# A change to a kernel

A Trainium2 kernel in raw Bass. Each change is traced through the code before it is run; then its result is given, and at the end why.

## The inputs

From the reference program:

~~~python
kernel_name = 'mk_conv_seq_d2_conv_nchw96_r4_490bd8'
~~~

The reference program's inputs, by name, type and shape:

~~~text
x: float32 [4, 24, 64, 64]
L0_conv_rpb_table: float32 [225, 3]
L0_conv_qkv_w: float32 [72, 24]
L0_conv_qkv_b: float32 [72]
L0_conv_proj_w: float32 [24, 24]
L0_conv_proj_b: float32 [24]
L0_conv_norm1_g: float32 [24]
L0_conv_norm1_b: float32 [24]
L0_conv_norm2_g: float32 [24]
L0_conv_norm2_b: float32 [24]
L0_conv_pin_w: float32 [126, 24]
L0_conv_dw_w: float32 [126, 1, 3, 3]
L0_conv_pout_w: float32 [24, 63]
L1_conv_w1: float32 [24, 24]
L1_conv_b1: float32 [24]
L1_conv_g1: float32 [24]
L1_conv_be1: float32 [24]
L1_conv_m1: float32 [24]
L1_conv_v1: float32 [24]
L1_conv_wg: float32 [48, 48]
L1_conv_bg: float32 [48]
L1_conv_gg: float32 [48]
L1_conv_beg: float32 [48]
L1_conv_mg: float32 [48]
L1_conv_vg: float32 [48]
L1_conv_w2: float32 [24, 48]
L1_conv_b2: float32 [24]
L1_conv_g2: float32 [24]
L1_conv_be2: float32 [24]
L1_conv_m2: float32 [24]
L1_conv_v2: float32 [24]
L1_conv_wf1: float32 [96, 24]
L1_conv_bf1: float32 [96]
L1_conv_wf2: float32 [24, 96]
L1_conv_bf2: float32 [24]
~~~

## The kernel

This version passes the check below. Parts that the changes do not touch are left out, as marked.

~~~python
from contextlib import ExitStack
import concourse.bass as bass
from concourse import mybir
F32 = mybir.dt.float32
F32R = mybir.dt.float32r
ALU = mybir.AluOpType
ACT = mybir.ActivationFunctionType
AX = mybir.AxisListType
B, C, H, W = 4, 24, 64, 64
NT = H * W
WS, SHIFT = 8, 4
NH, HD = 3, 8
HID = 63
BC = B * C
G2 = 2 * C
F4 = 4 * C
CH = 512
NCH = NT // CH
WT = WS * WS
NREG = 4
# ... lines 21 to 26 stand in the diff
PACK = {
    "eye": (128, 128), "wq": (KX, 128), "wk": (KX, 128), "wv": (KX, BC), "scales": (128, 4),
# ... lines 29 to 35 stand in the diff
PACK_AT, _at = {}, 0
for _name, (_r, _c) in PACK.items():
    PACK_AT[_name] = _at
    _at += _c
# ... lines 40 to 50 stand in the diff
        def sem(name):
            return ctx.enter_context(nc.semaphore(name))
        psum = ctx.enter_context(nc.psum_tensor("psum", [128, 8 * 512], F32))
        def bank(n, cols=512):
            return psum[:, 512 * n:512 * n + cols]
        pk = sb(ctx, "pk", [128, PACK_W])
        x1 = sb(ctx, "x1", [BC, H, W])
        small = sb(ctx, "small", [128, 16])
        wca = sb(ctx, "wca", [C * TA, 128])
        wcb = sb(ctx, "wcb", [C * TB, 128])
        sta = sb(ctx, "sta", [C * TA, 2, NT])
        stb = sb(ctx, "stb", [C * TB, 2, NT])
        def wt(name, c0=0, c1=None):
            r, c = PACK[name]
            a = PACK_AT[name]
            return pk[0:r, a + c0:a + (c if c1 is None else c1)]
        def vec(n):
            return wt("vecs", n, n + 1)
        stacked = [sta[0:BC, 0, :], stb[0:BC, 0, :]]
        att = ExitStack()
        xin = sb(att, "xin", [KX, NT])
        xtok = sb(att, "xtok", [128, NCH, GR * C])
        biasr = sb(att, "biasr", [128, 2, 2, NH * WT], F32R)
        posr = sb(att, "posr", [128, 128], F32R)
        cen = sb(att, "cen", [128, 2, GR, C])
        cen2 = sb(att, "cen2", [128, 2, GR, C])
        sqr = sb(att, "sqr", [128, 2, GR, C])
        sums = sb(att, "sums", [128, 2, GR])
        squares = sb(att, "squares", [128, 2, GR])
        var = sb(att, "var", [128, 2, GR])
        rstd = sb(att, "rstd", [128, 2, GR])
# ... lines 82 to 88 stand in the diff
        val = sb(att, "val", [128, 2, WS // 2, 2, 3, VW])
        diff = sb(att, "diff", [128, 2, 2, 2 * NH * WT])
        mx = sb(att, "mx", [128, 2, 2 * NH])
        pt = sb(att, "pt", [128, 2, 768])
        rz = sb(att, "rz", [128, 2, 12, 2])
        ot = sb(att, "ot", [128, 2, 2, 12, 16])
        mt = sb(att, "mt", [BC + 1, CH])
        x1s = sb(att, "x1s", [BC, 2, 8, W])
        att.close()
        late = ExitStack()
        gated = sb(late, "gated", [128, 2, NT])
        gel = sb(late, "gel", [64, 4, CH])
        x2 = sb(late, "x2", [BC, NT])
        hmin = sb(late, "hmin", [BC, 2, W])
        hpart = sb(late, "hpart", [BC, 2, 2, W])
        wmin = sb(late, "wmin", [BC, H, 2])
        near = sb(late, "near", [BC, 2, 8, W])
# ... lines 106 to 111 left out
        first_x_in, x_in, channels_in, rows_in = (sem(n) for n in ("first_x_in", "x_in", "channels_in", "rows_in"))
        first_in, bias_in, weights_in = sem("first_in"), sem("bias_in"), sem("weights_in")
        zeroed = sem("zeroed")
        bias_high, bias_ready = sem("bias_high"), sem("bias_ready")
        roots_ready, folding, folded = sem("roots_ready"), sem("folding"), sem("folded")
        shift_made, shift_ready = sem("shift_made"), sem("shift_ready")
        sum_ready, cen_ready, sqr_ready, ssq_ready, var_ready, rstd_ready, xhat_ready, xs_turned, xs_ready = (
            sem(n) for n in ("sum_ready", "cen_ready", "sqr_ready", "ssq_ready", "var_ready", "rstd_ready",
                             "xhat_ready", "xs_turned", "xs_ready"))
        rows_ready = sem("rows_ready")
# ... lines 122 to 127 stand in the diff
        q_made, k_made, stq_ready, kmv_ready = (sem(n) for n in ("q_made", "k_made", "stq_ready", "kmv_ready"))
        v0_made, v1_made, val_ready = sem("v0_made"), sem("v1_made"), sem("val_ready")
        scores_made, max_ready, diff_ready, turned, probs_ready, mixed = (
# ... lines 131 to 137 stand in the diff
        hpart_ready, hmin_ready = sem("hpart_ready"), sem("hmin_ready")
        near_ready, xj_ready, wg_made, gg_ready = (
            sem(n) for n in ("near_ready", "xj_ready", "wg_made", "gg_ready"))
        w2_made, x3_ready, wf1_made, gf_ready, wf2_made, yo_ready = (
            sem(n) for n in ("w2_made", "x3_ready", "wf1_made", "gf_ready", "wf2_made", "yo_ready"))
# ... lines 143 to 149 stand in the diff
            if isinstance(count, int) and count <= 0:
                return
# ... lines 152 to 171 stand in the diff
            tokens = xtok[:, :, :].rearrange("p m n -> p (m n)")
            two = 2 * GR * C
            p0, p1, p2, p3 = PACK_LOADS
            sp.dma_start(tokens[:, 0:two], xt[:, 0:two]).then_inc(first_x_in, 16)
            sp.dma_start(pk[:, p0:p1], pack[:, p0:p1]).then_inc(first_in, 16)
            sp.dma_start(xin[BC:KX, :], feat).then_inc(rows_in, 16)
            sp.dma_start(pk[:, p1:p2], pack[:, p1:p2]).then_inc(bias_in, 16)
# ... lines 179 to 216 stand in the diff
                for p in range(2):
                    own, other = slice(G2 * p, G2 * p + G2), slice(G2 * (1 - p), G2 * (1 - p) + G2)
                    sp.dma_start(chunk(stacked[p], c)[other], xj[own, c % 2, :]).then_inc(xj_in[c % 2], 16)
            place_xj(1)
            for c in range(NCH):
                if c + 2 < NCH:
                    place_xj(c + 2)
                sp.wait_ge(yo_ready, c + 1)
                sp.dma_start(out_rows[:, c * CH:(c + 1) * CH], yo[:, c % 2, :]).then_inc(stored[c % 2], 16)
            for par in range(2):
                sp.wait_ge(stored[par], 16 * NCH // 2)
        @block.gpsimd
# ... lines 229 to 236 stand in the diff
            for x in range(2):
                l = g.memset(blocks[64 * x:64 * x + 64, :, 2 * 2 * HD + x:2 * 2 * HD + x + 1], 1.0)
            l.then_inc(zeroed, 1)
            pool.wait_ge(zeroed, 2)
# ... lines 241 to 258 stand in the diff
                if isinstance(m, int) and m == 0:
                    g.tensor_copy(x1[:, H - SHIFT:H, :], x1s[:, par, 0:SHIFT])
                    g.tensor_copy(x1[:, 0:8 - SHIFT, :], x1s[:, par, SHIFT:8]).then_inc(x1_ready, 1)
                else:
# ... lines 263 to 272 stand in the diff
                if first:
                    root(0, m + 3, var_ready, rstd_ready)
                if second:
                    second_norm(i - 1, par)
                if before:
                    keep_x1(m - 1, 1 - par)
            step(0, 0, before=False, second=False)
            step(0, 1, second=False)
            with pool.Fori(1, 3) as i:
                step(i, 0)
                step(i, 1)
# ... lines 284 to 291 stand in the diff
                if isinstance(c, int) and c == 2:
                    pool.wait_ge(wg_made, 2)
                else:
                    wait(pool, xj_in[par], 32 * (i - 1 + par))
                g.tensor_tensor(xj[:, par, :], chunk(stacked[0], c), near[:, par].rearrange("p r w -> p (r w)"),
                                ALU.subtract).then_inc(xj_ready, 1)
            sub_near(0, 1)
            sub_near(1, 0)
# ... lines 300 to 304 left out
        def _(pe):
            mm = nc.tensor.matmul
            def make_qk(m, par):
# ... lines 308 to 310 left out
                mm(bank(6), wt("wq"), xs[:, par, :], start=True, stop=True).then_inc(q_made, 1)
                mm(bank(7), wt("wk"), xs[:, par, :], start=True, stop=True).then_inc(k_made, 1)
            def make_v(m, par):
                for odd, (free, made) in enumerate(((stq_ready, v0_made), (kmv_ready, v1_made))):
                    pe.wait_ge(free, m + 1)
                    for w in range(WS // 2):
                        t0 = (2 * w + odd) * WT
                        l = mm(bank(6 + odd)[0:WT, BC * w:BC * w + BC], xs[:, par, t0:t0 + WT], wt("wv"),
                               start=True, stop=True)
                    l.then_inc(made, 1)
            def turn_xhat(m):
                pe.wait_ge(xhat_ready, m + 1)
                for k in range(TOK):
                    l = nc.tensor.transpose(bank(7)[0:BC, 128 * k:128 * k + 128], xhat[:, k, :], wt("eye"))
# ... lines 325 to 333 stand in the diff
                n = WS * m + w
                if w == 0:
                    pe.wait_ge(stq_ready, m + 1)
                    pe.wait_ge(kmv_ready, m + 1)
                wait(pe, diff_ready, n - 1)
                s = bank(w % 2, 2 * NH * WT)
                mm(s, posr[:, :], biasr[:, w % 2].rearrange("k p n -> k (p n)"), start=True, stop=True)
                for p in range(2):
# ... lines 342 to 345 left out
            def turn(t, w0):
                pe.wait_ge(diff_ready, 2 * (t + 1))
                wait(pe, probs_ready, t)
                for p in range(2):
                    for k in range(3):
                        at = 384 * p + 128 * k
                        l = nc.tensor.transpose(psum[:, 1024 + at:1024 + at + 128],
                                                diff[:, (w0 // 2) % 2, p, 128 * k:128 * k + 128], wt("eye"))
                l.then_inc(turned, 1)
            def mix(m, l, par):
# ... lines 356 to 361 left out
                o = bank(4 + l // 2)
                for p in range(2):
                    for k in range(3):
                        at, src = VW * (6 * (l % 2) + 3 * p + k), 384 * p + 128 * k
                        x = mm(o[:, at:at + VW], pt[:, l % 2, src:src + 128], val[:, par, l, p, k, :],
                               start=True, stop=True)
                x.then_inc(mixed, 1)
            def turn_out(m, par):
                pe.wait_ge(ot_ready, 2 * m + 2)
                flat = ot[:, par].rearrange("k a n c -> k (a n c)")
                for k in range(4):
                    l = nc.tensor.transpose(bank(6)[0:BC, 128 * k:128 * k + 128], flat[:, BC * k:BC * k + BC],
                                            wt("eye"))
                l.then_inc(out_turned, 1)
            def project(m):
                pe.wait_ge(mt_ready, m + 1)
                src = mt[:, :].rearrange("k (t j q) -> k j t q", j=2, q=WT)
                dst = bank(6)[0:BC].rearrange("k (t e q) -> k e t q", e=2, q=WT)
                for e in range(2):
                    for j in range(2):
                        at = BC * (2 * e + j)
                        l = mm(dst[:, e], wt("wproj", at, at + BC), src[:, j], start=(j == 0), stop=(j == 1))
# ... lines 384 to 441 left out
            pe.wait_ge(folded, 1)
            pe.wait_ge(cen2_ready, 8)
            def gated_out(n):
                pe.wait_ge(gated_ready, (B - 1) * NCH + n + 1)
                wait(pe, x2_ready, n - 1)
                for p in range(2):
                    l = mm(bank(4 + n % 2)[0:BC], wt("pout", BC * p, BC * p + BC), chunk(gated[:, p, :], n),
                           start=(p == 0), stop=(p == 1))
                l.then_inc(pout_made, 1)
            def first_product(n):
                pe.wait_ge(x2_ready, n + 1)
                wait(pe, h_doubled, n - 1)
                mm(bank(6 + n % 2)[0:BC], wt("w1"), chunk(x2, n), start=True, stop=True).then_inc(w1_made, 1)
            for b in range(B):
                pe.wait_ge(edged, b + 1)
                for c in range(NCH):
                    u = NCH * b + c
                    wait(pe, gated_ready, u - 3)
                    mm(bank(u % 4), wca[:, :], chunk(sta[:, b % 2], c), start=True, stop=False)
                    mm(bank(u % 4), wcb[:, :], chunk(stb[:, b % 2], c), start=False, stop=True)\
                        .then_inc(conv_made, 1)
                    if b == B - 1 and c >= 1:
                        gated_out(c - 1)
                    if b == B - 1 and c >= 2:
                        first_product(c - 2)
            gated_out(NCH - 1)
            first_product(NCH - 2)
            first_product(NCH - 1)
            def grapher_in_first():
                for p in range(2):
                    mm(bank(p)[0:BC], wt("wgh", BC * p, BC * p + BC), chunk(stacked[0], 0), start=True, stop=False)
                pe.wait_ge(xj_ready, 1)
                for p in range(2):
                    mm(bank(p)[0:BC], wt("wgx", BC * p, BC * p + BC), xj[:, 0, :], start=False, stop=True)\
                        .then_inc(wg_made, 1)
            def grapher_in(i, par):
                pe.wait_ge(xj_in[par], 32 * (i + par))
                wait(pe, gg_ready, 2 * (2 * i + par))
                for p in range(2):
                    mm(bank(p)[0:BC], wt("wg", BC * p, BC * p + BC), chunk(stacked[p], 2 * i + par),
                       start=True, stop=True).then_inc(wg_made, 1)
            def grapher_out(c, par):
                wait(pe, x3_ready, c)
                for p in range(2):
                    pe.wait_ge(gg_ready, 2 * c + p + 1)
                    l = mm(bank(2)[0:BC], wt("w2", BC * p, BC * p + BC), gg[:, par, p, :],
                           start=(p == 0), stop=(p == 1))
                l.then_inc(w2_made, 1)
            def mlp_in(c, par):
                pe.wait_ge(x3_ready, c + 1)
                wait(pe, gf_ready, 3 * c)
                for f in range(3):
                    mm(bank(3 + f), wt("wf1", 128 * f, 128 * f + 128), x3[:, par, :], start=True, stop=True)\
                        .then_inc(wf1_made, 1)
            def mlp_out(c, par):
                wait(pe, yo_ready, c)
                for f in range(3):
                    pe.wait_ge(gf_ready, 3 * c + f + 1)
                    l = mm(bank(6)[0:BC], wt("wf2", BC * f, BC * f + BC), gf[:, par, f, :],
                           start=(f == 0), stop=(f == 2))
                l.then_inc(wf2_made, 1)
            for f in range(3):
                l = mm(bank(3)[:, f:f + 1], wt("wf1", 128 * f, 128 * f + 128), col(T2), start=True, stop=True)
            l.then_inc(shift_made, 1)
            grapher_in_first()
            pe.wait_ge(h_doubled, NCH)
# ... lines 508 to 523 left out
        def _(act):
            a = nc.scalar.activation
            def square(k, m, par, centred, done):
# ... lines 527 to 529 left out
                a(sqr[:, k], (cen2 if k else cen)[:, par], ACT.Square).then_inc(done, 1)
            def take_xs(m, par):
                act.wait_ge(xs_turned, m + 1)
                wait(act, v1_made, m - 1)
                a(xs[0:BC, par, :], bank(7)[0:BC], ACT.Identity, bias=vec(V_N1B), scale=vec(V_N1G))\
                    .then_inc(xs_ready, 1)
            def take_qk(m, par):
                act.wait_ge(q_made, m + 1)
                wait(act, scores_made, WS * (m - 1))
                for b in range(B):
                    rows = slice(32 * b, 32 * b + 32)
                    l = a(stq[rows, par, b // 2, :, 64 * (b % 2):64 * (b % 2) + 64],
                          bank(6)[rows].rearrange("p (w t) -> p w t", t=WT), ACT.Copy,
                          scale=wt("scales", 3, 4)[rows])
                l.then_inc(stq_ready, 1)
                act.wait_ge(k_made, m + 1)
                for i in range(NH):
                    base = kmv[:, par, 0, i, :]
                    dst = bass.AP(base.tensor, base.offset, [
                        base.ap[0], [2 * NH * WT, WS // 2], [NH * WT + (NH - 1 - 2 * i) * WT, 2], [1, WT]])
                    l = a(dst, bank(7).rearrange("p (w e t) -> p w e t", e=2, t=WT), ACT.Copy,
                          scale=wt("scales", i, i + 1))
                l.then_inc(kmv_ready, 1)
            def take_v(m, par):
# ... lines 554 to 556 left out
                for k, halves in enumerate(PLACES):
                    for x, (odd, i) in enumerate(halves):
                        v = bank(6 + odd)[0:WT, 0:4 * BC].rearrange("k (x j c) -> k x j c", j=2, c=C)
                        dst = val[64 * x:64 * x + 64, par, :, :, k, 0:4 * HD]\
                            .rearrange("k t p (j c) -> k (t p) j c", j=2)[:, :, :, HD * x:HD * x + HD]
                        l = a(dst, v[:, :, :, HD * i:HD * i + HD], ACT.Copy)
                l.then_inc(val_ready, 1)
            def take_out(m):
                act.wait_ge(out_turned, m + 1)
                wait(act, projected, m)
                a(mt[0:BC, :], bank(6)[0:BC], ACT.Copy).then_inc(mt_ready, 1)
# ... lines 568 to 571 left out
            def attend(m, par, coming=True, after=True, before=True, second=True):
                for l in range(4):
# ... lines 574 to 582 left out
                    if l == 2 and before:
                        take_out(m - 1)
# ... lines 585 to 592 left out
            a(col(R1), vec(V_V1), ACT.Sqrt, bias=vec(V_BNEPS))
            a(col(R2), vec(V_V2), ACT.Sqrt, bias=vec(V_BNEPS))
            a(col(RG), wt("vecs_g", 4, 5), ACT.Sqrt, bias=vec(V_BNEPS)).then_inc(roots_ready, 1)
            take_xs(0, 0)
            act.wait_ge(zeroed, 2)
            take_qk(0, 0)
            take_v(0, 0)
            take_xs(1, 1)
            exps(0, 0)
            attend(0, 0, before=False, second=False)
            attend(1, 1, second=False)
            with act.Fori(1, 3) as i:
                attend(2 * i, 0)
# ... lines 606 to 617 stand in the diff
                    a(chunk(x, n), bank(6 + n % 2)[0:BC], ACT.Identity, bias=col(T1), scale=col(S1)).then_inc(done, 1)
            act.wait_ge(folded, 1)
            for u in range(B * NCH):
                act.wait_ge(conv_made, u + 1)
                wait(act, gated_ready, u - 3)
                a(gel[:, u % 4, :], bank(u % 4)[0:64], ACT.Gelu).then_inc(gelu_ready, 1)
                c = u - (B - 1) * NCH
                if c >= 2:
                    normed(c - 2)
            normed(NCH - 2)
            normed(NCH - 1)
            def gelu_g(c, par):
                wait(act, w2_made, c - 1)
                for p in range(2):
                    act.wait_ge(wg_made, 2 * c + p + 1)
                    a(gg[:, par, p, :], bank(p)[0:BC], ACT.Gelu, bias=col(TG), scale=col(SG)).then_inc(gg_ready, 1)
            def gelu_f(c, par):
                wait(act, wf2_made, c - 1)
                for f in range(3):
                    act.wait_ge(wf1_made, 3 * c + f + 1)
                    a(gf[:, par, f, :], bank(3 + f), ACT.Gelu, bias=small[:, BF + f:BF + f + 1]).then_inc(gf_ready, 1)
# ... lines 639 to 651 left out
        def _(dve):
            v = nc.vector
            def centre(k, m, par):
                if k == 0:
                    src = (xtok[:, m, :] if isinstance(m, int) else xtok[:, bass.ds(m, 1), :].rearrange(
# ... lines 657 to 659 left out
                    summed, done, dst = sum_ready, cen_ready, cen[:, par]
                else:
                    src = bank(7)[:, 0:TOK * BC].rearrange("p (g c) -> p g c", c=C)
                    dve.wait_ge(x1_turned, m + 1)
                    if isinstance(m, int) and m >= 5:
                        dve.wait_ge(y_ready, m - 1)
                    summed, done, dst = sum2_ready, cen2_ready, cen2[:, par]
                v.tensor_reduce(sums[:, k, :], src, AX.X, ALU.add).then_inc(summed, 1)
                dve.wait_ge(summed, m + 1)
                v.scalar_tensor_tensor(dst, sums[:, k, :].unsqueeze(2).to_broadcast([128, GR, C]), -1.0 / C, src,
                                       ALU.mult, ALU.add).then_inc(done, 1)
            def variance(k, m):
                squared_, summed, done = ((sqr_ready, ssq_ready, var_ready), (sqr2_ready, ssq2_ready, var2_ready))[k]
                dve.wait_ge(squared_, m + 1)
                v.tensor_reduce(squares[:, k, :], sqr[:, k], AX.X, ALU.add).then_inc(summed, 1)
                dve.wait_ge(summed, m + 1)
                v.tensor_scalar(var[:, k, :], squares[:, k, :], 1.0 / C, LN_EPS, ALU.mult, ALU.add).then_inc(done, 1)
            def normalise(k, m, par):
                deviation = rstd[:, k, :].unsqueeze(2).to_broadcast([128, GR, C])
                if k == 0:
                    dve.wait_ge(rstd_ready, m + 1)
                    wait(dve, xs_turned, m)
                    v.tensor_tensor(xhat[:, :, :].rearrange("p k (b c) -> p (k b) c", c=C), cen[:, par],
                                    deviation, ALU.mult).then_inc(xhat_ready, 1)
                else:
                    dve.wait_ge(rstd2_ready, m + 1)
                    dve.wait_ge(gained_ready, m + 1)
                    v.tensor_tensor(cen2[:, par], gained[:, :, :], deviation, ALU.mult).then_inc(norm2_ready, 1)
            def subtract_max(m, w0):
                def by_head(w):
                    return bank(w % 2, 2 * NH * WT).rearrange("p (g k) -> p g k", k=WT)
# ... lines 691 to 694 left out
                for w in (w0, w0 + 1):
                    dve.wait_ge(max_ready, WS * m + w + 1)
                    dst = diff[:, (w0 // 2) % 2, :, NH * WT * (w % 2):NH * WT * (w % 2 + 1)]
                    v.tensor_tensor(dst.rearrange("p i (h k) -> p i h k", k=WT),
                                    by_head(w).rearrange("p (i h) k -> p i h k", i=2),
                                    mx[:, w % 2, :].rearrange("p (i h) -> p i h", i=2).unsqueeze(3)
                                    .to_broadcast([128, 2, NH, WT]), ALU.subtract).then_inc(diff_ready, 1)
            def divide(m, half, par):
                g = 2 * m + half
                dve.wait_ge(mixed, 2 * g + 2)
                o = bank(4 + half, 12 * VW).rearrange("p (n c) -> p n c", c=VW)
                v.reciprocal(rz[:, half], o[:, :, 4 * HD:4 * HD + 2]).then_inc(rz_ready, 1)
                dve.wait_ge(rz_ready, g + 1)
                wait(dve, out_turned, m - 1)
                for j in range(2):
                    rows = slice(64 * j, 64 * j + 64)
                    l = v.tensor_tensor(ot[rows, par, half].rearrange("p n (x d) -> p n x d", d=HD),
                                        o[rows, :, 2 * HD * j:2 * HD * j + 2 * HD]
                                        .rearrange("p n (x d) -> p n x d", d=HD),
                                        rz[rows, half].unsqueeze(3).to_broadcast([64, 12, 2, HD]), ALU.mult)
                l.then_inc(ot_ready, 1)
            def residual(m, par):
                dve.wait_ge(projected, m + 1)
                if isinstance(m, int) and m >= 5:
                    dve.wait_ge(x1_ready, m - 1)
                src = bank(6)[0:BC].rearrange("p (w r s) -> p w r s", r=WS, s=WS)
                add = chunk(xin[0:BC], m).rearrange("p (w r s) -> p w r s", r=WS, s=WS)
                dst = x1s[:, par]
                cut = WS - SHIFT
                v.tensor_tensor(dst[:, :, SHIFT:W - cut].rearrange("p r (w s) -> p w r s", s=WS),
                                src[:, 0:WS - 1], add[:, 0:WS - 1], ALU.add)
                v.tensor_tensor(dst[:, :, W - cut:W], src[:, WS - 1, :, 0:cut], add[:, WS - 1, :, 0:cut], ALU.add)
                v.tensor_tensor(dst[:, :, 0:SHIFT], src[:, WS - 1, :, cut:], add[:, WS - 1, :, cut:], ALU.add)\
# ... lines 728 to 731 left out
            def attend(m, par, coming=True, after=True, before=True, second=True):
# ... lines 733 to 746 left out
                if coming:
                    normalise(0, m + 2, par)
# ... lines 749 to 757 left out
                if second:
                    normalise(1, m - 2, par)
# ... lines 760 to 768 left out
            v.tensor_copy(posr[:, :], wt("posi"))
            places = [(odd, p, WT * i, WT * (NH - 1 - i if odd else i))
                      for odd in range(2) for i in range(NH) for p in range(2)]
            for odd, p, src, at in places:
                l = v.tensor_copy(biasr[0:WT, odd, p, at:at + WT], wt("rpb", src, src + WT))
            l.then_inc(bias_high, 1)
            normalise(0, 0, 0)
            variance(0, 1)
            dve.wait_ge(bias_high, 1)
            for odd, p, src, at in places:
                l = v.tensor_tensor(biasr[64:128, odd, p, at:at + WT], wt("rpb", src, src + WT),
                                    biasr[0:WT, odd, p, at:at + WT].bitcast(F32), ALU.subtract)
            l.then_inc(bias_ready, 1)
            normalise(0, 1, 1)
# ... lines 783 to 789 left out
            v.reciprocal(small[0:BC, R1:RG + 1], small[0:BC, R1:RG + 1]).then_inc(folding, 1)
            dve.wait_ge(folding, 1)
            norms = ((S1, R1, vec(V_G1), vec(V_B1), vec(V_M1), vec(V_BE1), T1),
                     (S2, R2, vec(V_G2), vec(V_B2), vec(V_M2), vec(V_BE2), T2),
                     (SG, RG, wt("vecs_g", 1, 2), wt("vecs_g", 0, 1), wt("vecs_g", 3, 4), wt("vecs_g", 2, 3), TG))
            for s, r, gain, b0, mean, beta, t in norms:
                v.tensor_tensor(col(s), col(r), gain, ALU.mult)
                l = v.tensor_tensor(col(t), b0, mean, ALU.subtract)
            l.then_inc(folding, 1)
# ... lines 799 to 806 stand in the diff
                attend(2 * i + 1, 1)
            attend(6, 0, coming=False)
            attend(7, 1, coming=False, after=False)
            centre(1, 6, 0)
            variance(1, 6)
            residual(7, 1)
# ... lines 813 to 822 stand in the diff
                        l = v.tensor_scalar(image[:, :, w:w + 1], image[:, :, w:w + 1],
                                            wt("edge", 2 * n + side, 2 * n + side + 1)[0:rows], None, ALU.mult)
                l.then_inc(edged, 1)
            def row_minima(n):
                v.tensor_reduce(wmin[:, 8 * n:8 * n + 8, :],
                                chunk(stacked[0], n).rearrange("p (r x q) -> p r q x", q=2, x=W // 2), AX.X, ALU.min)
            def parity_minima(n):
                dve.wait_ge(h_ready, n + 1)
                here = chunk(stacked[0], n)
                part = hmin if n == 0 else hpart[:, n % 2]
                v.tensor_reduce(part[:, :, :], here.rearrange("p (r q w) -> p q w r", q=2, w=W), AX.X, ALU.min)\
                    .then_inc(hpart_ready, 1)
                if n < NCH - 3:
# ... lines 836 to 840 left out
            def nearest(c, par):
                wait(dve, xj_ready, c - 1)
                for q in range(2):
                    wm = wmin[:, bass.ts(c, 8), :].rearrange("p (r q) x -> p q r x", q=2)[:, q]
                    v.tensor_tensor(near[:, par].rearrange("p (r q) (w x) -> p q r w x", q=2, x=2)[:, q],
                                    hmin[:, q, :].rearrange("p (w x) -> p w x", x=2).unsqueeze(1)
                                    .to_broadcast([BC, 4, W // 2, 2]),
                                    wm.unsqueeze(2).to_broadcast([BC, 4, W // 2, 2]), ALU.min)\
                        .then_inc(near_ready, 1)
            def second_residual(n):
                dve.wait_ge(pout_made, n + 1)
                v.tensor_tensor(chunk(x2, n), bank(4 + n % 2)[0:BC],
                                x1[:, 8 * n:8 * n + 8, :].rearrange("p r w -> p (r w)"), ALU.add)\
                    .then_inc(x2_ready, 1)
            edges(0)
            for b in range(B):
                for c in range(NCH):
                    u = NCH * b + c
                    if c == NCH // 2 and b + 1 < B:
                        edges(b + 1)
                    dve.wait_ge(gelu_ready, u + 1)
                    v.tensor_tensor(gated[64 * (b % 2):64 * (b % 2) + 64, b // 2, c * CH:(c + 1) * CH],
                                    bank(u % 4)[64:128], gel[:, u % 4, :], ALU.mult).then_inc(gated_ready, 1)
                    if b == B - 1 and c >= 1:
                        second_residual(c - 1)
                    if b == B - 1 and c >= 3:
                        parity_minima(c - 3)
            second_residual(NCH - 1)
            parity_minima(NCH - 3)
            parity_minima(NCH - 2)
            parity_minima(NCH - 1)
# ... lines 872 to 876 left out
            for n in range(NCH - 3, NCH):
                row_minima(n)
            dve.wait_ge(shift_made, 1)
            v.tensor_tensor(small[:, BF:BF + 3], bank(3)[:, 0:3], wt("bf1"), ALU.add).then_inc(shift_ready, 1)
            def add_shortcut(c, par):
                dve.wait_ge(w2_made, c + 1)
                wait(dve, wf1_made, c - 1)
                v.scalar_tensor_tensor(x3[:, par, :], bank(2)[0:BC], col(S2), chunk(x2, c), ALU.mult, ALU.add)\
                    .then_inc(x3_ready, 1)
            def finish(i, par):
                dve.wait_ge(wf2_made, 2 * i + par + 1)
                wait(dve, stored[par], 16 * i)
                v.tensor_scalar(yo[:, par, :], bank(6)[0:BC], vec(V_BF2), None, ALU.add).then_inc(yo_ready, 1)
# ... lines 890 to 902 left out
    return nc
def lay_out(a):
    import numpy as np
    f = np.float32
    img, half = np.arange(B), np.arange(2)
    def blocks(w, rows=None, cols=None):
        o, n = w.shape
        m = np.zeros((B * n, B * o), f)
# ... lines 911 to 916 stand in the diff
    last_col = np.arange(W) >= W - SHIFT
    region = (2 * np.roll(last_row, WS)[:, None] + last_col[None, :]).reshape(H // WS, WS, W // WS, WS)
    region = region.transpose(0, 2, 1, 3).reshape(NT)
    feat = np.zeros((1 + NREG, NT), f)
    feat[0] = 1.0
    for r in range(NREG):
        feat[1 + r] = region == r
    qkv_w, qkv_b = a["L0_conv_qkv_w"], a["L0_conv_qkv_b"]
    p = {n: np.zeros(shape, f) for n, shape in PACK.items()}
    for b in range(B):
        rows = slice(C * b, C * b + C)
        p["wq"][rows, 32 * b:32 * b + C] = qkv_w[0:C].T
        p["wk"][rows, 32 * b:32 * b + C] = qkv_w[C:2 * C].T
        p["wv"][rows, rows] = qkv_w[2 * C:].T
        p["wq"][BC, 32 * b:32 * b + C] = qkv_b[0:C]
        p["wk"][BC, 32 * b:32 * b + C] = qkv_b[C:2 * C]
        p["wv"][BC, rows] = qkv_b[2 * C:]
# ... lines 934 to 942 left out
        for y, (odd, i) in enumerate(place for halves in PLACES for place in halves):
            at, to = 2 * C * pair + HD * y, BC * (2 * odd + j) + C * b
            p["wproj"][at:at + HD, to:to + C] = a["L0_conv_proj_w"][:, HD * i:HD * i + HD].T
        for odd in range(2):
            p["wproj"][BC, 2 * BC * odd + C * b:2 * BC * odd + C * b + C] = a["L0_conv_proj_b"]
        p["pout"][64 * j:64 * j + HID, BC * pair + C * b:BC * pair + C * b + C] = a["L0_conv_pout_w"].T
        cols = slice(BC * pair + G2 * j, BC * pair + G2 * j + G2)
        p["wgh"][rows, cols] = a["L1_conv_wg"][:, 0:C].T
        p["wgx"][rows, cols] = a["L1_conv_wg"][:, C:].T
        other = slice(G2 * (1 - pair) + C * j, G2 * (1 - pair) + C * j + C)
        p["wg"][rows, cols] = a["L1_conv_wg"][:, 0:C].T
        p["wg"][other, cols] = a["L1_conv_wg"][:, C:].T
        p["w2"][G2 * j:G2 * j + G2, BC * pair + C * b:BC * pair + C * b + C] = a["L1_conv_w2"].T
        p["wf1"][rows, F4 * b:F4 * b + F4] = a["L1_conv_wf1"].T
    y, z = np.divmod(np.arange(WT), WS)
    at = (y[:, None] - y[None, :] + WS - 1) * (2 * WS - 1) + z[:, None] - z[None, :] + WS - 1
    p["rpb"][:] = a["L0_conv_rpb_table"][at].transpose(0, 2, 1).reshape(WT, NH * WT)
# ... lines 960 to 963 left out
                   "L1_conv_be2", "L1_conv_m2", "L1_conv_v2", "L1_conv_bf2"]
    for n, name in enumerate(per_channel):
        p["vecs"][:, n] = np.tile(a[name], B)
    p["gain2"][:], p["shift2"][:] = a["L0_conv_norm2_g"], a["L0_conv_norm2_b"]
    p["vecs"][:, V_BNEPS] = BN_EPS
    for n, name in enumerate(["bg", "gg", "beg", "mg", "vg"]):
        p["vecs_g"][:, n] = np.tile(a["L1_conv_" + name], 2)
    p["bf1"][:] = np.tile(a["L1_conv_bf1"], B).reshape(3, 128).T
# ... lines 972 to 988 stand in the diff
    tokens = x.reshape(BC, NT // 128, 128).transpose(2, 1, 0).reshape(128, -1)
    return {"xw": np.ascontiguousarray(x), "xt": np.ascontiguousarray(tokens), "feat": feat, "pack": pack}
def kernel(**inputs):
    import numpy as np
    import concourse.bacc as bacc
    from concourse.bass_utils import run_bass_kernel_spmd
    arrays = lay_out({name: np.asarray(value) for name, value in inputs.items()})
    nc = bacc.Bacc("TRN2", target_bir_lowering=False, num_devices=1)
    args = [nc.dram_tensor(n, v.shape, F32, kind="ExternalInput").ap() for n, v in arrays.items()]
    out = nc.dram_tensor("out", (B, C, H, W), F32, kind="ExternalOutput").ap()
    build(nc, *args, out)
    return run_bass_kernel_spmd(nc, [arrays], core_ids=[0]).results[0]["out"]
~~~

## The check

Each version is built for the chip and then run in the instruction-level simulator with its race detector on. The run must end, and the outputs must be finite and agree with the reference within bounds. A version can fail by a data race, a semaphore race, a deadlock, NaN or inf, wrong values, a read of memory that it has not written, or a refusal by the build. The simulator fills memory that was never written with NaN and refuses most reads of bytes that still belong to an earlier tile. The race detector takes semaphore waits and drains, with what follows from them, as order. Queue order serves between TensorE's matmuls and transposes, except in the row-tile case below; on another engine it does not order a compute instruction's write after an earlier compute instruction's read, whatever the distance. It also counts as data races, when nothing orders them, two engines on one PSUM bank and 32-partition quadrant, reads included; two matmuls from different row tiles of one tiling mode into one bank and quadrant; and two Pool instructions in which different Q7 cores both read or both write the same 16 partitions, the cores being counted from each operand's start partition. A wait on an engine's compute instruction covers its earlier compute instructions. Most reads of SBUF or PSUM bytes last written under another tensor's name are refused, padding included.

## Change 1, to the kernel above

~~~diff
--- before.py
+++ after.py
@@ -21,6 +21,7 @@
 KX = BC + 1 + NREG
 TOK = CH // 128
 GR = TOK * B
+TAP_RUNS = (((0, 0, 3), (3, 3, 2)), ((0, 6, 3), (3, 5, 1)))
 TA, TB = 5, 4
 MASKED = -100.0
 LN_EPS, BN_EPS = 1e-5, 1e-5
@@ -29,7 +30,7 @@
     "vecs": (BC, 15), "vecs_g": (BC, 5),
     "rpb": (WT, NH * WT), "posi": (128, 128),
     "wproj": (BC + 1, 4 * BC), "gain2": (128, C), "shift2": (128, C), "edge": (C * TA, 4),
-    "bf1": (128, 3), "pin": (C * TA, 128), "dwa": (C * TA, 128), "dwb": (C * TB, 128),
+    "bf1": (128, 3), "pina": (C * TA, 128), "pinb": (C * TB, 128), "dwa": (C * TA, 128), "dwb": (C * TB, 128),
     "pout": (128, 2 * BC), "w1": (BC, BC), "wg": (BC, 2 * BC), "wgh": (BC, 2 * BC), "wgx": (BC, 2 * BC),
     "w2": (BC, 2 * BC), "wf1": (BC, B * F4), "wf2": (128, 3 * BC),
 }
@@ -40,11 +41,12 @@
 PACK_W = _at
 PACK_LOADS = (0, PACK_AT["rpb"], PACK_AT["wproj"], PACK_W)
 (V_N1G, V_N1B, V_B1, V_G1, V_BE1, V_M1, V_V1, V_B2, V_G2, V_BE2, V_M2, V_V2, V_BF2, V_BNEPS) = range(14)
+PAD = 128
 EARLY = (H - SHIFT - 2 * WS) * W * C // NT
 PLACES = (((0, 0), (0, 1)), ((0, 2), (1, 2)), ((1, 1), (1, 0)))
 VW = 2 * 2 * HD + 2
 def build(nc, xw, xt, feat, pack, out):
-    scratch = nc.dram_tensor("scratch", [B, C * NT], F32, kind="Internal").ap()
+    scratch = nc.dram_tensor("scratch", [B, PAD + C * NT + PAD], F32, kind="Internal").ap()
     with ExitStack() as ctx:
         def sb(stack, name, shape, dt=F32):
             return stack.enter_context(nc.sbuf_tensor(name, shape, dt))
@@ -82,7 +84,7 @@
         power = sb(att, "power", [128, GR])
         xhat = sb(att, "xhat", [128, TOK, BC])
         gained = sb(att, "gained", [128, GR, C])
-        ytok = sb(att, "ytok", [128, 2, GR, C])
+        ytok = sb(att, "ytok", [128, 2, B, TOK * C])
         xs = sb(att, "xs", [KX, 2, CH])
         stq = sb(att, "stq", [128, 2, 2, WS, 128])
         kmv = sb(att, "kmv", [128, 2, WS, NH, WT])
@@ -122,6 +124,8 @@
         x1_turned, sum2_ready, cen2_ready, sqr2_ready, ssq2_ready, var2_ready, rstd2_ready = (
             sem(n) for n in ("x1_turned", "sum2_ready", "cen2_ready", "sqr2_ready", "ssq2_ready", "var2_ready",
                              "rstd2_ready"))
+        last_root, last_rstd, last_norm, last_y = (
+            sem(n) for n in ("last_root", "last_rstd", "last_norm", "last_y"))
         gained_ready, norm2_ready, y_ready = sem("gained_ready"), sem("norm2_ready"), sem("y_ready")
         wrap_stored = sem("wrap_stored")
         y_stored = [sem(f"y_stored{par}") for par in range(2)]
@@ -131,7 +135,7 @@
             sem(n) for n in ("scores_made", "max_ready", "diff_ready", "turned", "probs_ready", "mixed"))
         rz_ready, ot_ready, out_turned, mt_ready, projected, x1s_ready, x1_ready = (
             sem(n) for n in ("rz_ready", "ot_ready", "out_turned", "mt_ready", "projected", "x1s_ready", "x1_ready"))
-        borders, stack_in, edged = sem("borders"), [sem(f"stack_in{j}") for j in range(2)], sem("edged")
+        pads_in, stack_in, edged = sem("pads_in"), [sem(f"stack_in{j}") for j in range(2)], sem("edged")
         conv_made, gelu_ready, gated_ready = sem("conv_made"), sem("gelu_ready"), sem("gated_ready")
         pout_made, x2_ready, w1_made, h_ready = sem("pout_made"), sem("x2_ready"), sem("w1_made"), sem("h_ready")
         h_doubled = sem("h_doubled")
@@ -143,7 +147,7 @@
         xj_in = [sem(f"xj_in{par}") for par in range(2)]
         stored = [sem(f"stored{par}") for par in range(2)]
         S1, T1, S2, T2, SG, TG, BF = 0, 1, 2, 3, 4, 5, 6
-        R1, R2, RG = 9, 10, 11
+        R1, R2, RG, ROOT = 9, 10, 11, 12
         def col(n, rows=BC):
             return small[0:rows, n:n + 1]
         def wait(eng, s, count):
@@ -152,20 +156,21 @@
             eng.wait_ge(s, count)
         def chunk(buf, n):
             return buf[:, bass.ts(n, CH)]
-        def tap_range(t):
-            off = (t // 3 - 1) * W + t % 3 - 1
-            return max(0, -off), max(0, off), NT - abs(off)
+        def shift_of(par):
+            shift = wt("shift2").unsqueeze(1).unsqueeze(1).to_broadcast([128, TOK, B, C])
+            return (ytok[:, par].rearrange("p b (k c) -> p k b c", c=C),
+                    cen2[:, par].rearrange("p (k b) c -> p k b c", b=B), shift)
+        RUNS = tuple((stack, k, t, n) for stack, runs in zip((sta, stb), TAP_RUNS) for k, t, n in runs)
         def y_count(m):
-            return 16 * B * (m // 2 + 2)
-        def load_copies(queue, b, taps, c0, c1):
-            src = scratch[b].rearrange("(c n) -> c n", c=C)
-            for t in taps:
-                stack, k = (sta, t) if t < TA else (stb, t - TA)
-                d0, s0, n = tap_range(t)
-                queue.dma_start(stack[C * k + c0:C * k + c1, b % 2, d0:d0 + n], src[c0:c1, s0:s0 + n])\
-                    .then_inc(stack_in[b % 2], 16)
+            return 16 * (m // 2 + 2)
+        def load_copies(queue, b, runs, c0, c1):
+            for stack, k, t, n in runs:
+                src = scratch[b]
+                off = PAD + (t // 3 - 1) * W + t % 3 - 1 + c0 * NT
+                src = bass.AP(src.tensor, src.offset + off, [[NT, c1 - c0], [1, n], [1, NT]])
+                queue.dma_start(stack[C * k + n * c0:C * k + n * c1, b % 2, :], src).then_inc(stack_in[b % 2], 16)
         def stack_count(b):
-            return 16 * (TA + TB) * (b // 2 + 1 + (b % 2 == 0))
+            return 16 * len(RUNS) * (b // 2 + 1 + (b % 2 == 0))
         block = ctx.enter_context(nc.Block())
         @block.sync
         def _(sp):
@@ -179,38 +184,43 @@
             sp.dma_start(tokens[:, two:], xt[:, two:]).then_inc(x_in, 16)
             sp.dma_start(pk[:, p2:p3], pack[:, p2:p3]).then_inc(weights_in, 16)
             sp.dma_start(xin[0:BC, :], xw).then_inc(channels_in, 16)
+            sp.dma_start(bass.AP(scratch.tensor, 0, [[2 * PAD + C * NT, B], [PAD + C * NT, 2], [1, PAD]]),
+                         feat[0:1, 0:2 * B * PAD].rearrange("o (b e n) -> (o b) e n", b=B, e=2))\
+                .then_inc(pads_in, 16)
             def store_y(m, par):
-                sp.wait_ge(y_ready, m + 1)
+                if isinstance(m, int) and m == NCH - 1:
+                    sp.wait_ge(last_y, 1)
+                else:
+                    sp.wait_ge(y_ready, m + 1)
                 at = (8 * m - SHIFT) * W
-                parts = [(0, TOK, at, y_stored[par])]
+                parts = [(slice(0, 128), at, y_stored[par])]
                 if isinstance(m, int) and m == 0:
-                    parts = [(0, TOK // 2, NT + at, wrap_stored), (TOK // 2, TOK // 2, 0, y_stored[par])]
-                for k0, k, token, done in parts:
+                    parts = [(slice(0, 64), NT + at, wrap_stored), (slice(64, 128), 0, y_stored[par])]
+                for own, token, done in parts:
                     if done is not wrap_stored and len(parts) > 1:
-                        sp.wait_ge(wrap_stored, 16 * B)
-                    for b in range(B):
-                        dst = scratch[b].rearrange("(t c) -> t c", c=C)[bass.ds(token, 128 * k), :]
-                        sp.dma_start(dst.rearrange("(k p) c -> p k c", p=128),
-                                     ytok[:, par].rearrange("p (k b) c -> p k b c", b=B)[:, k0:k0 + k, b, :])\
-                            .then_inc(done, 16)
+                        sp.wait_ge(wrap_stored, 16)
+                    count = TOK * (own.stop - own.start)
+                    dst = scratch[:, PAD:PAD + C * NT].rearrange("b (t c) -> b t c", c=C)[:, bass.ds(token, count), :]
+                    sp.dma_start(dst.rearrange("b (p k) c -> p b (k c)", k=TOK), ytok[own, par])\
+                        .then_inc(done, 16)
             store_y(0, 0)
             store_y(1, 1)
             with sp.Fori(1, 3) as i:
                 store_y(2 * i, 0)
                 store_y(2 * i + 1, 1)
-            sp.wait_ge(borders, 1)
+            sp.wait_ge(pads_in, 16)
             for m in (4, 5):
                 sp.wait_ge(y_stored[m % 2], y_count(m))
-            load_copies(sp, 0, range(TA + TB), 0, EARLY)
+            load_copies(sp, 0, RUNS, 0, EARLY)
             store_y(6, 0)
             store_y(7, 1)
             for m in (6, 7):
                 sp.wait_ge(y_stored[m % 2], y_count(m))
-            load_copies(sp, 0, range(TA), EARLY, C)
+            load_copies(sp, 0, RUNS[:2], EARLY, C)
             for b in range(1, B):
                 if b >= 2:
                     sp.wait_ge(conv_made, NCH * (b - 1))
-                load_copies(sp, b, range(TA + TB), 0, C)
+                load_copies(sp, b, RUNS, 0, C)
             out_rows = out.rearrange("b c h w -> (b c) (h w)")
             def place_xj(c):
                 sp.wait_ge(xj_ready, c + 1)
@@ -229,8 +239,8 @@
         def _(pool):
             g = nc.gpsimd
             g.memset(stq[:], 0.0)
-            g.memset(power[:], -0.5).then_inc(y_stored[0], 16 * B)
-            g.memset(mt[:], 1.0).then_inc(y_stored[1], 16 * B)
+            g.memset(power[:], -0.5).then_inc(y_stored[0], 16)
+            g.memset(mt[:], 1.0).then_inc(y_stored[1], 16)
             g.memset(val[:], 0.0).then_inc(zeroed, 1)
             pool.wait_ge(zeroed, 1)
             blocks = val[:, :, :, :, :, :].rearrange("k a t p n c -> k (a t p n) c")
@@ -241,18 +251,18 @@
             def root(k, n, varied, done):
                 pool.wait_ge(varied, n)
                 g.tensor_tensor(rstd[:, k, :], var[:, k, :], power[:, :], ALU.pow).then_inc(done, 1)
-            def second_norm(i, par):
-                m = 2 * i + par
+            def with_gain(m, par):
                 pool.wait_ge(cen2_ready, m + 1)
                 g.tensor_tensor(gained[:, :, :], cen2[:, par],
                                 wt("gain2").unsqueeze(1).to_broadcast([128, GR, C]), ALU.mult)\
                     .then_inc(gained_ready, 1)
+            def second_norm(i, par):
+                m = 2 * i + par
+                with_gain(m, par)
                 root(1, m + 1, var2_ready, rstd2_ready)
                 pool.wait_ge(norm2_ready, m + 1)
-                pool.wait_ge(y_stored[par], 16 * B * (i + 1))
-                g.tensor_tensor(ytok[:, par], cen2[:, par],
-                                wt("shift2").unsqueeze(1).to_broadcast([128, GR, C]), ALU.add)\
-                    .then_inc(y_ready, 1)
+                pool.wait_ge(y_stored[par], 16 * (i + 1))
+                g.tensor_tensor(*shift_of(par), ALU.add).then_inc(y_ready, 1)
             def keep_x1(m, par):
                 pool.wait_ge(x1s_ready, m + 1)
                 r0 = 8 * m - SHIFT
@@ -263,10 +273,6 @@
                     g.tensor_copy(x1[:, bass.ds(r0, 8), :], x1s[:, par]).then_inc(x1_ready, 1)
             root(0, 1, var_ready, rstd_ready)
             root(0, 2, var_ready, rstd_ready)
-            for stack in (sta, stb):
-                g.memset(stack[:, :, 0:W + 1], 0.0)
-                l = g.memset(stack[:, :, NT - W - 1:NT], 0.0)
-            l.then_inc(borders, 1)
             pool.wait_ge(weights_in, 16)
             def step(i, par, first=True, before=True, second=True):
                 m = 2 * i + par
@@ -284,8 +290,8 @@
             step(3, 0, first=False)
             step(3, 1, first=False)
             second_norm(3, 0)
+            with_gain(7, 1)
             keep_x1(7, 1)
-            second_norm(3, 1)
             def sub_near(i, par):
                 c = 2 * i + par
                 pool.wait_ge(near_ready, 2 * (c + 1))
@@ -325,9 +331,9 @@
                 l.then_inc(xs_turned, 1)
             def turn_x1(m, par):
                 pe.wait_ge(x1s_ready, m + 1)
-                rows = x1s[:, par].rearrange("k r w -> k (r w)")
+                rows = x1s[:, par].rearrange("b r w -> b (r w)").rearrange("b (p k) -> b k p", k=TOK)
                 for k in range(TOK):
-                    l = nc.tensor.transpose(bank(7)[:, BC * k:BC * k + BC], rows[:, 128 * k:128 * k + 128],
+                    l = nc.tensor.transpose(bank(7)[:, BC * k:BC * k + BC], rows[:, k, :],
                                             wt("eye", 0, BC)[0:BC])
                 l.then_inc(x1_turned, 1)
             def scores(m, w, par):
@@ -606,12 +612,16 @@
                 attend(2 * i + 1, 1)
             attend(6, 0, coming=False)
             attend(7, 1, coming=False, after=False)
+            take_out(7)
             square(1, 6, 0, cen2_ready, sqr2_ready)
-            take_out(7)
+            a(small[0:BC, ROOT:ROOT + 1], vec(V_BNEPS), ACT.Sqrt)
             square(1, 7, 1, cen2_ready, sqr2_ready)
+            act.wait_ge(var2_ready, NCH)
+            act.wait_ge(rstd2_ready, NCH - 1)
+            a(rstd[:, 1, :], var[:, 1, :], ACT.Sqrt).then_inc(last_root, 1)
             for m in (6, 7):
                 act.wait_ge(y_stored[m % 2], y_count(m))
-            load_copies(act, 0, range(TA, TA + TB), EARLY, C)
+            load_copies(act, 0, RUNS[2:], EARLY, C)
             def normed(n):
                 act.wait_ge(w1_made, n + 1)
                 for x, done in zip(stacked, (h_ready, h_doubled)):
@@ -799,8 +809,8 @@
             dve.wait_ge(folding, 2)
             for s, r, gain, b0, mean, beta, t in norms:
                 l = v.scalar_tensor_tensor(col(t), col(t), col(s), beta, ALU.mult, ALU.add)
-            v.tensor_tensor(wca[:, :], wt("pin"), wt("dwa"), ALU.mult)
-            v.tensor_tensor(wcb[:, :], wt("pin")[0:C * TB], wt("dwb"), ALU.mult).then_inc(folded, 1)
+            v.tensor_tensor(wca[:, :], wt("pina"), wt("dwa"), ALU.mult)
+            v.tensor_tensor(wcb[:, :], wt("pinb"), wt("dwb"), ALU.mult).then_inc(folded, 1)
             attend(1, 1, second=False)
             with dve.Fori(1, 3) as i:
                 attend(2 * i, 0)
@@ -813,10 +823,20 @@
             normalise(1, 6, 0)
             centre(1, 7, 1)
             variance(1, 7)
-            normalise(1, 7, 1)
+            dve.wait_ge(last_root, 1)
+            v.reciprocal(rstd[:, 1, :], rstd[:, 1, :]).then_inc(last_rstd, 1)
+            dve.wait_ge(last_rstd, 1)
+            dve.wait_ge(gained_ready, NCH)
+            v.tensor_tensor(cen2[:, 1], gained[:, :, :], rstd[:, 1, :].unsqueeze(2).to_broadcast([128, GR, C]),
+                            ALU.mult).then_inc(last_norm, 1)
+            dve.wait_ge(last_norm, 1)
+            dve.wait_ge(y_stored[1], y_count(5))
+            v.tensor_tensor(*shift_of(1), ALU.add).then_inc(last_y, 1)
             def edges(b):
                 j = b % 2
                 dve.wait_ge(stack_in[j], stack_count(b))
+                v.memset(sta[0:3 * C, j, 0:W], 0.0)
+                v.memset(stb[0:3 * C, j, NT - W:NT], 0.0)
                 for n, (stack, rows) in enumerate(((sta, C * TA), (stb, C * TB))):
                     image = stack[:, j].rearrange("k (h w) -> k h w", w=W)
                     for side, w in enumerate((0, W - 1)):
@@ -911,6 +931,9 @@
         for b in range(B):
             m[n * b:n * b + n, o * b:o * b + o] = w.T
         return m
+    def stack_rows(n):
+        return [(slice(C * k + j, C * (k + count), count), t + j)
+                for k, t, count in TAP_RUNS[n] for j in range(count)]
     x = np.roll(a["x"], (WS - SHIFT, -SHIFT), axis=(2, 3))
     x = x.reshape(BC, H // WS, WS, W // WS, WS).transpose(0, 1, 3, 2, 4).reshape(BC, NT)
     last_row = np.arange(H) >= H - SHIFT
@@ -972,17 +995,16 @@
     pin, taps = a["L0_conv_pin_w"], a["L0_conv_dw_w"].reshape(2 * HID, 9)
     for part in range(2):
         outs, src = slice(64 * part, 64 * part + HID), slice(HID * part, HID * part + HID)
-        for t in range(TA + TB):
-            name, k = ("dwa", t) if t < TA else ("dwb", t - TA)
-            if t < TA:
-                p["pin"][C * t:C * t + C, outs] = pin[src].T
-            p[name][C * k:C * k + C, outs] = taps[None, src, t]
+        for n, (weights, taps_of) in enumerate((("pina", "dwa"), ("pinb", "dwb"))):
+            for rows, t in stack_rows(n):
+                p[weights][rows, outs] = pin[src].T
+                p[taps_of][rows, outs] = taps[None, src, t]
     p["w1"][:] = blocks(a["L1_conv_w1"])
     p["wf2"][:] = blocks(a["L1_conv_wf2"]).reshape(3, 128, BC).transpose(1, 0, 2).reshape(128, 3 * BC)
-    for n, (first, count) in enumerate(((0, TA), (TA, TB))):
-        for k in range(count):
+    for n in range(2):
+        for rows, t in stack_rows(n):
             for side, reach in enumerate((0, 2)):
-                p["edge"][C * k:C * k + C, 2 * n + side] = (first + k) % 3 != reach
+                p["edge"][rows, 2 * n + side] = t % 3 != reach
     pack = np.zeros((128, PACK_W), f)
     for n, (r, c) in PACK.items():
         pack[0:r, PACK_AT[n]:PACK_AT[n] + c] = p[n]
~~~

### Trace

1. The hunks in order.
 - Constants: `TAP_RUNS` is added. `pin` is split into `pina` and `pinb`. `PAD = 128`, and scratch rows become 128+98304+128 floats.
 - Buffers and semaphores: `ytok` is reshaped to [128,2,B,96]. `last_root`, `last_rstd`, `last_norm` and `last_y` are new, `pads_in` replaces `borders`, and column `ROOT` = 12 of `small` is new.
 - Helpers: `shift_of`, `RUNS`, `y_count`, `load_copies` and `stack_count` change.
 - SP: a pad DMA is added. `store_y` makes one DMA per part and waits `last_y` for m = 7.
 - Pool: the memset increments are 16, `with_gain` is split out, and the border memsets are gone. The tail is `with_gain(7, 1)`, `keep_x1(7, 1)`, and `second_norm(3, 1)` is removed.
 - PE: `turn_x1` takes every fourth token.
 - ACT: `take_out(7)` moves earlier, and a dummy Sqrt and the last root are added.
 - DVE: it makes the last reciprocal, product and shift. `edges` gains two memsets.
 - Host: weights, taps and edge masks are reordered.

2. Token layout. The transpose puts token 4p+k at partition p, slot k, from `"b (p k) -> b k p"`. `cen2` holds (k b) c and `shift_of` writes `ytok` as b (k c). The store uses `"b (p k) c -> p b (k c)"`, so each token lands at its place. For m = 0, partitions 0..63 are 256 tokens, going to rows 60..63, and the rest go to token 0. Values agree.

3. Taps. Row C*k + n*c + j reads channel c with offset PAD + base + j. The host's `stack_rows` gives `slice(C*k+j, C*(k+count), count)` with tap t+j, the same row. The `sta` runs are taps 0..2 and 3..4; the `stb` runs are 6..8 and 5. The lowest address is 128-65 = 63. The highest is 65 past the data, inside the back pad. Bounds close. Rows carried over from a neighbouring channel are the first image row for taps 0..2 and the last for 6..8, which the memsets of `sta[0:3*C, j, 0:W]` and `stb[0:3*C, j, NT-W:NT]` clear. Column leaks are cleared by `edge`.

4. Is early loading safe? EARLY = 44*64*24//4096 = 16. The load reads up to 65536+64, while m = 5 ends at row 44, element 67584. `y_count(4)` = 64 = 16 initial + three stores, and likewise for m = 5. Closed.

5. Is the pad written before ACT reads it? ACT has no wait on `pads_in`. SP waits `pads_in` 16 before `store_y(6, 0)`, and ACT waits `y_stored[0]` >= 80, which needs that store. Ordered. The source `feat[0]` is 1.0, so it is finite.

6. The stack count. `stack_in` expects 64 per image: 4 runs. For b = 0, j = 0, 4 early + 2 SP late + 2 ACT late = 8 DMAs = 128, and `stack_count(0)` = 16*4*2 = 128. b = 2 gives 192 and b = 1 gives 64. Exact totals, closed.

7. The last norm. ACT waits `var2_ready` 8 and `rstd2_ready` 7. DVE's `normalise(1, 6, 0)` precedes `variance(1, 7)`, so its read of `rstd[:, 1]` is over. Pool's root for m = 6 gives `rstd2_ready` 7 with no need of m = 7. DVE then waits `last_root`, `last_rstd`, `gained_ready` 8 and `last_norm`, and `y_stored[1]` >= `y_count(5)` = 64 before writing `ytok`. `with_gain(7, 1)` overwrites `gained` only after `second_norm(3, 0)` waited `norm2_ready` 7. No cycle and no hazard here. `centre(1, 7, 1)` waits `y_ready` 6, still reached; `y_ready` ends at 7 and SP uses `last_y` for m = 7.

8. ACT's order: `take_out(7)` needs `out_turned` 8, which follows `ot_ready` 16 from DVE's `attend(7)`. The PE tail is left out, but nothing printed makes `out_turned` 8 wait for `square(1, 6, ...)`. `ROOT` is written once and nobody reads it; DVE's reciprocal covers columns 9..11.

9. The removed block. `second_norm(3, 1)` formerly followed `keep_x1(7, 1)` on Pool and made `y_ready` 8. SP's store, the stack loads, `edged` and the convolution hung on it, so every later DVE read was after `keep_x1(7)`. Now Pool issues `with_gain(7, 1)` (giving `gained_ready` 8) and afterwards `keep_x1(7, 1)`. What waits for its `x1_ready` 8?

10. `keep_x1(7, 1)` has r0 = 52 and writes `x1[:, 52:60]`. `second_residual(6)` reads `x1[:, 48:56]` and `second_residual(7)` reads rows 56..63. The only wait in that function is `dve.wait_ge(pout_made, n + 1)`. `pout_made` follows `gated_ready`, `conv_made`, `edged`, `stack_in`, and those follow `last_y`, which is DVE's. DVE's wait on Pool is `gained_ready` 8, raised before `keep_x1(7)`. `residual(7, 1)` waits `x1_ready` only to 6. Pool's next work, `sub_near`, comes after the residuals. No printed edge leads from `keep_x1(7)` to those reads. The same holds for its read of `x1s`, an `att` tensor whose space the `late` tensors reuse.

11. Could an unseen line hold the wait? DVE from `edges(0)` through `second_residual(NCH - 1)` is printed, as are PE's convolution loop and ACT's gelu loop. Parts of the PE and ACT attention code are left out, but the passing version did not need such a wait, since `y_ready` 8 covered it.

12. `edges` itself. `v.memset(sta[0:3*C, j, 0:W], 0.0)` is followed by `v.tensor_scalar(image[:, :, w:w+1], image[:, :, w:w+1], ...)`, with w = 0 and 63. Its h = 0 element lies in the memset's bytes: DVE writes, then reads and rewrites, with no semaphore between. The `stb` memset has the same overlap at h = 63. The Trainium skill's VectorE page states that the pipeline DRAIN does not make a same-engine read after write safe, and that a semaphore or one intervening op removes the measured staleness. One `stb` memset lies between for `sta`, so silicon may give right values, but the check counts waits and drains as order. Elsewhere this kernel puts `dve.wait_ge(bias_high, 1)` between such a pair even with several ops between them. A second unordered pair, met at `edges(0)`.

13. Weighing. Layout, counts, taps and bounds agree, and no deadlock was found. Two unordered accesses remain: the memset against the column mask in `edges`, met first, and `keep_x1(7)` against `second_residual(6)` and `(7)`. Neither depends on values, which would probably come out right. The forecast is a data race.

Verdict before the run: it fails with a data race (chance of passing: 7 in 100).

### Result

The version failed with a data race.

~~~text
RaceCondition: Single-core race (core 0)
READ(sta) without proper synchronization with prior op WRITE(sta) which is DVE instruction #328, but this READ is only synchronized with DVE instructions through #327.
Prior Instruction I-2786 : DVE Memset wait:S[stack_in0]>=128 out=[dt.float32@sta_set:[[8192, 72], [1, 64]]] mode=Const constant=0 
Current Instruction I-2788 : DVE TensorScalarPtr out=[dt.float32@sta_set:[[8192, 120], [64, 64]]] in=[dt.float32@sta_set:[[8192, 120], [64, 64]], dt.float32@pk_set+1256:[[3503, 120], [1, 1]]] op0=AluOpType.mult reverse0=False op1=AluOpType.bypass reverse1=False apply_transpose=False is_tensor_scalar_addr=False is_scalar_tensor_tensor=False is_tensor_tensor_scan=False negate_second_output=False 
~~~

## Trying a fix

Step 12 found it: DVE instruction #328 is I-2786, the `sta` memset after `stack_in0` 128; I-2788 is the `w = 0` mask, ordered only through #327. Both memsets need a semaphore before the masks. Steps 9 and 10's missing `x1_ready` 8 wait is mended too.

~~~diff
--- before.py
+++ after.py
@@ -140,4 +140,5 @@
         pout_made, x2_ready, w1_made, h_ready = sem("pout_made"), sem("x2_ready"), sem("w1_made"), sem("h_ready")
         h_doubled = sem("h_doubled")
+        cleared = sem("cleared")
         hpart_ready, hmin_ready = sem("hpart_ready"), sem("hmin_ready")
         near_ready, xj_ready, wg_made, gg_ready = (
@@ -837,5 +838,6 @@
                 dve.wait_ge(stack_in[j], stack_count(b))
                 v.memset(sta[0:3 * C, j, 0:W], 0.0)
-                v.memset(stb[0:3 * C, j, NT - W:NT], 0.0)
+                v.memset(stb[0:3 * C, j, NT - W:NT], 0.0).then_inc(cleared, 1)
+                dve.wait_ge(cleared, b + 1)
                 for n, (stack, rows) in enumerate(((sta, C * TA), (stb, C * TB))):
                     image = stack[:, j].rearrange("k (h w) -> k h w", w=W)
@@ -873,4 +875,5 @@
                                 x1[:, 8 * n:8 * n + 8, :].rearrange("p r w -> p (r w)"), ALU.add)\
                     .then_inc(x2_ready, 1)
+            dve.wait_ge(x1_ready, NCH)
             edges(0)
             for b in range(B):
~~~

`cleared` rises once per `edges(b)`, and its wait covers both memsets. Eight `keep_x1` calls raise `x1_ready` to 8. The last needs only `residual(7, 1)` and `with_gain(7, 1)`, both fed earlier, so no cycle arises. Waiting before `edges(0)` also orders the `x1s` reads before the `late` writers through `edged`. The remaining risk is a race in left-out attention lines or a fault in the new tail that the first message hid. Chance of passing: 84 in 100.

The patched version passed the check.

The run confirms that both hunks together pass; neither was tested alone, so the `x1_ready` hunk is not proven, and the patched version was not run on a chip. The patch cures the pair. Its wait before `edges(0)` adds more order than the `x1` reads need: `edges` and the earlier convolutions do not touch `x1`. "needs only": Pool's `second_norm(3, 0)` also comes first, waiting `norm2_ready` 7.

## Why change 1 failed

The deciding rule is the check's: semaphore waits and drains give order, while DVE queue order does not order a read after an earlier write. Before the change, Pool zeroed the borders, and `borders`, SP's loads and `stack_in` ordered that before DVE.

On a chip, one intervening DVE op removed the measured staleness, and the `stb` memset stands between, so only the checker likely objects to this pair (not run on a chip).

The trace in hindsight. The forecast was right. Step 12 decided it, and step 13 correctly ranked it first. The counts recompute: `stack_count(0)` = 128, `y_count(6)` = 80, `y_count(5)` = 64, load end 65600 against 67584.

Step 10's aside that the `x1s` read is endangered by `late` tensors that "reuse" its space is a guess: some allocations are left out, and the printed sizes put `x1s` past `gated`, `gel` and `x2`.

Step 10's main finding, `x1[:, 52:60]` against `second_residual(6)` and `(7)`, was not reported, as the run stopped earlier. The patched version's wait orders it, and through `edged` it orders the `x1s` read before the convolution too. No run shows whether the check would have refused a version without that wait. Step 11 says that DVE's code from `edges(0)` through `second_residual(NCH - 1)` is printed, but lines 836 to 840, inside `parity_minima`, are left out, and `parity_minima(0)` to `(3)` run before `second_residual(6)`. So that no wait stood there rests partly on lines not shown.

To carry over. When zeroing moves from one engine's start-up code to the engine that later rewrites the same bytes, check for a semaphore wait or a drain between the memset and the first overlapping read. When an instruction that raised a count is removed, look for what else that count had ordered.
